# A change to a kernel

A Trainium2 kernel in raw Bass. Each change is traced through the code before it is run; then its result is given, and at the end why.

## The reference

~~~python
import numpy as np
import jax
import jax.numpy as jnp
def _softmax(x, axis=-1):
    return jax.nn.softmax(x, axis=axis)
def _gelu(x):
    return jax.nn.gelu(x, approximate=True)
def _silu(x):
    return jax.nn.silu(x)
def _sigmoid(x):
    return jax.nn.sigmoid(x)
def _layernorm(x, axis=-1, eps=1e-05):
    m = jnp.mean(x, axis=axis, keepdims=True)
    v = jnp.var(x, axis=axis, keepdims=True)
    return (x - m) / jnp.sqrt(v + eps)
def _scatter_add(tgt, idx, src, axis=0):
    return tgt.at[idx].add(src)
def _segment_sum(src, seg, n):
    return jax.ops.segment_sum(src, seg, n)
kernel_name = 'mk_adj_preln_d1_adj_r2_953be4'
def setup_inputs(seed: int=0):
    np.random.seed(seed)
    _w = jnp.asarray
    def _rec_inputs():
        import jax
        import jax.numpy as jnp
        _gk = jax.random.key(seed)
        x = -0.0005207 + 1.001 * jax.random.normal(jax.random.fold_in(_gk, 1), (8192, 128), jnp.float32)
        _a = jax.random.bernoulli(jax.random.fold_in(_gk, 2), 0.00195312, (8192, 8192))
        adj = _a.astype(jnp.int32)
        return (x, adj)
    x, adj = _rec_inputs()
    def _L0_gnn_setup():
        import jax, jax.numpy as jnp
        import numpy as np
        ALPHA = 0.2
        key = jax.random.key(seed)
        k1, k2, k3, k4 = jax.random.split(key, 4)
        N, Fin, Fout = (4096, 128, 128)
        h = jax.random.normal(k1, (N, Fin), dtype=jnp.float32)
        adj = jax.random.randint(k2, (N, N), 0, 2, dtype=jnp.int32)
        wlim = np.sqrt(6.0 / (Fin + Fout)).astype(np.float32)
        W = jax.random.uniform(k3, (Fin, Fout), dtype=jnp.float32, minval=-wlim, maxval=wlim)
        alim = np.sqrt(6.0 / (2 * Fout + 1)).astype(np.float32)
        a = jax.random.uniform(k4, (2 * Fout, 1), dtype=jnp.float32, minval=-alim, maxval=alim)
        return {'h': h, 'adj': adj, 'W': W, 'a': a}
    _L0_gnn_all = _L0_gnn_setup()
    _L0_gnn_in = {k: v for k, v in _L0_gnn_all.items() if k in ('W', 'a')}
    del _L0_gnn_all
    return {'x': x, 'adj': adj, 'L0_gnn_W': _L0_gnn_in['W'], 'L0_gnn_a': _L0_gnn_in['a']}
def reference(x, adj, L0_gnn_W, L0_gnn_a):
    import jax
    import jax.numpy as jnp
    def _L0_gnn_ref(h, adj, W, a):
        import jax, jax.numpy as jnp
        import numpy as np
        ALPHA = 0.2
        Fout = W.shape[1]
        Wh = h @ W
        a1, a2 = (a[:Fout, 0], a[Fout:, 0])
        f1 = Wh @ a1
        f2 = Wh @ a2
        e = jax.nn.leaky_relu(f1[:, None] + f2[None, :], negative_slope=ALPHA)
        e = jnp.where(adj == 0, -jnp.inf, e)
        attention = jax.nn.softmax(e, axis=1)
        h_prime = attention @ Wh
        return h_prime
    h = jnp.maximum(_layernorm(x, axis=-1), 0.0)
    x = x + _L0_gnn_ref(h, adj, L0_gnn_W, L0_gnn_a)
    return x
_drawn_inputs = setup_inputs
def setup_inputs(seed=0):
    import zlib
    import numpy as np
    out = dict(_drawn_inputs(seed))
    spreads = {}
    factors = {}
    for name, (base, spread) in spreads.items():
        noise = np.random.default_rng([zlib.crc32(name.encode()), seed]).standard_normal(out[name].shape)
        drawn = base * np.exp(spread * noise) if base else spread * noise
        out[name] = jnp.asarray(drawn.astype(out[name].dtype))
    for name, factor in factors.items():
        out[name] = (out[name] * factor).astype(out[name].dtype)
    return out
~~~

## The kernel

This version passes the check below. Parts that the changes do not touch are left out, as marked.

~~~python
import math
from contextlib import ExitStack
import concourse.bass as bass
from concourse import mybir
ALU = mybir.AluOpType
ACT = mybir.ActivationFunctionType
AX_X = mybir.AxisListType.X
F32 = mybir.dt.float32
F16 = mybir.dt.float16
BF16 = mybir.dt.bfloat16
U8 = mybir.dt.uint8
U16 = mybir.dt.uint16
I32 = mybir.dt.int32
P = 128
PACK = 4
BANK = 512
CHUNK = PACK * BANK
SLOPE = 0.2
EPS = 1e-5
LOW = 2048.0
NEG = 3.0e38
F2_LIMIT = 6.0
WH_LIMITS = (2.0 ** -8, 2.0 ** 6)
SCALE = 256.0
CAP = 32000.0
CUT = 1.0 - 2.0 ** -11
TOP = 512.0
NORM = 1.01
SECOND = 200.0
SPLIT = 256.0 / SECOND
ABOVE = 0.1
def gat_kernel(nc, x, adj, W, a, out):
    N, D = x.shape
    Fo = W.shape[1]
    NB = N // P
    NQ = NB // PACK
    NC = N // CHUNK
    KC = CHUNK // BANK
    UN = NC * KC
    GC = PACK * NC
    NW = 8
    MR = 4
    AHEAD = 6
    EARLY = 10
    HALF = PACK // 2
    E1 = Fo + 1
    WC = Fo + 2
    LOADS = [(0, 1), (1, 2), (2, 4), (4, 6), (6, 10), (10, 16)]
    BATCHES = [(0, 2), (2, 4), (4, 6), (6, 10), (10, 16)]
    CENTRED = 2
    STATS = {0: (6, 7), 1: (8, 9), 2: (10,), 3: (11, 12), 4: (13, 14), 5: (15,)}
    ROOTS = {0: 2, 2: 3, 6: 4}
    SECONDS = {0: (2,), 13: (16,), 14: (17, 18), 15: (19, 20, 21)}
    MIXES = {13: (15, 16), 14: (17, 18), 15: (19,)}
    PARTS = {0: (12,), 1: (13,), 2: (14, 15)}
    FIRSTS = {3: 4, 6: 5, 10: 6, 14: 7}
    HALVES = {4: 4, 7: 5, 11: 6, 15: 7}
    assert D == P and Fo == P and N % CHUNK == 0 and GC == NQ and UN == NQ and BATCHES[-1][1] == NQ
    def batch_of(g):
        return next(k for k, (lo, hi) in enumerate(BATCHES) if lo <= g < hi)
    with ExitStack() as ctx:
        def sb(name, shape, dt):
            return ctx.enter_context(nc.sbuf_tensor(name, shape, dt))
        def ps(name, shape, dt):
            return ctx.enter_context(nc.psum_tensor(name, shape, dt))
        def sem(name):
            return ctx.enter_context(nc.semaphore(name))
        xm = sb("xm", [P, NQ, BANK], F32)
        masks = sb("masks", [P, GC, CHUNK], U8)
        wh = sb("wh", [P, NB, WC], F32)
        pairs = sb("pairs", [P, NB, 2 * WC], F16)
        marks = sb("marks", [P, MR, CHUNK], U8)
        wt_ring = sb("wt_ring", [P, NW, BANK], F32)
        xn = sb("xn", [P, 2, BANK], F32)
        ht = sb("ht", [P, 2, BANK], F32)
        tmp = sb("tmp", [P, 2, PACK, E1], F32)
        fin = sb("fin", [P, PACK, 2 * E1], F32)
        ident = sb("ident", [P, P], F32)
        wx = sb("wx", [P, WC], F32)
        wt = sb("wt", [P, P], F32)
        a_sb = sb("a_sb", [P, 2], F32)
        a_row = sb("a_row", [2, P], F32)
        cst = sb("cst", [P, 3], F32)
        stats = sb("stats", [P, NB, 3], F32)
        small = sb("small", [P, 7, NB], F32)
        packed = sb("packed", [P, NB, 2], F32)
        low = sb("low", [P, 1], F32)
        lim = sb("lim", [P, 3], F32)
        glim = sb("glim", [P, 3], F32)
        gs = sb("gs", [P, 2], F32)
        flag = sb("flag", [P, 1], I32)
        e_next = sb("e_next", [P, PACK], F32)
        inv = sb("inv", [P, PACK], F32)
        gm = sb("gm", [P, PACK, 8], F32)
        acc = ps("acc", [P, 4, BANK], F32)
        stage = ps("stage", [P, 4, BANK], F32)
        s = {n: sem(n) for n in (
            "w_loaded", "a_loaded", *(f"x_loaded{k}" for k in range(len(LOADS))),
            "adj_loaded0", "adj_loaded1", "adj_loaded2", "adj_loaded3",
            "adj_second0", "adj_second1", "adj_second2", "adj_second3",
            *(f"first_loaded{u}" for u in range(UN)),
            "ident_zero", "ident_ready", "cst_ready", "rows_done", "out_stored", "x_again",
            "dve_step", "var_ready", "log_ready", "root_ready", "ln_ready", "xn_dve", "xn_pool", "xt_ready", "ht_ready", "whp_ready", "wh_first", "mean_ready", "wh_ready", "at_ready", "a_kept",
            "wtp_ready", "wt_ready", "wap_ready", "wx_ready", "norms_ready",
            "exps_ready", "packed_ready", "e_ready", "rowp_ready", "e_kept", "row_ready",
            "scaled_ready", "high_ready", "pair_ready",
            "second_ready", "mixed", "marked", "lows_scaled", "sums_ready", "inv_ready", "fin_scaled", "limits_ready", "limits_turned", "flag_ready",
            "transposed", "weighted", "used", "acc_done", "acc_free",
            "g_fin", "g_step", "g_shift", "g_probs", "g_tp", "g_t", "g_sums")}
        adj_loaded = [s[f"adj_loaded{c}"] for c in range(NC)]
        adj_second = [s[f"adj_second{c}"] for c in range(NC)]
        first_loaded = [s[f"first_loaded{k}"] for k in range(UN)]
        x_loaded = [s[f"x_loaded{k}"] for k in range(len(LOADS))]
        x_dram = x.rearrange("(q p s) d -> p q (s d)", p=P, s=PACK)
        out_dram = out.rearrange("(q p s) d -> p q (s d)", p=P, s=PACK)
        adj_dram = adj.rearrange("(q p s) (c k) -> q s c p k", p=P, s=PACK, k=CHUNK)
        adj_half = adj.rearrange("(q p s) (c k) -> q c p s k", p=P, s=PACK, k=CHUNK)
        adj_first = adj.rearrange("(q p s) (b k) -> q b p s k", p=P, s=PACK, k=BANK)
        words = masks.bitcast(F32)
        edges4 = masks.bitcast(I32)[:].rearrange("p (c h a) k -> p c h a k", h=2, a=2)
        twos = masks.bitcast(U16)[:].rearrange("p (c h a) k -> p c h a k", h=2, a=2)
        pairv = pairs[:].rearrange("p t (h c) -> p t h c", h=2)
        wtq = wt_ring[:].rearrange("p w (h k) -> p w h k", h=2)
        wtv = wt_ring.bitcast(F16)[:].rearrange("p w (r i h) -> p w r h i", r=PACK, h=2)
        exps = stage[:, 3, 256 - 2 * PACK:256].rearrange("p (r e) -> p r e", e=2)
        packedv = packed.bitcast(F16)[:].rearrange("p t (e h) -> p t e h", h=2)
        split = marks.bitcast(U16)
        squares = fin[:, 0, 0:P]
        row = pairs.bitcast(F32)[:].rearrange("p t c -> p (t c)")[:, 0:N]
        f2q = row.rearrange("p (q k s) -> p q s k", k=P, s=PACK)
        score, drop = (wt_ring[:, k * KC:(k + 1) * KC, :].rearrange("p w k -> p (w k)") for k in range(2))
        scoreq = score.rearrange("p (k i s) -> p k s i", i=P, s=PACK)
        probt = marks.bitcast(F32)
        block = ctx.enter_context(nc.Block())
        @block.sync
        def _(sp):
            def load_x(k):
                lo, hi = LOADS[k]
                sp.dma_start(xm[:, lo:hi, :], x_dram[:, lo:hi, :]).then_inc(x_loaded[k], 16)
            load_x(0)
            load_x(1)
            load_x(2)
            for k, part in ((3, 0), (4, 1), (5, 3)):
                sp.wait_ge(first_loaded[part], 16)
                load_x(k)
            with sp.Fori(0, NQ - 1) as q:
                sp.wait_ge(s["rows_done"], (q + 1) * PACK)
                sp.dma_start(out_dram[:, q, :], xm[:, q, :]).then_inc(s["out_stored"], 16)
            sp.wait_ge(s["flag_ready"], 1)
            fast = sp.value_load(flag[0:1, 0:1], min_val=0, max_val=1)
            for r in range(PACK):
                sp.wait_ge(s["rows_done"], NB - PACK + r + 1)
                sl = slice(r * P, (r + 1) * P)
                sp.dma_start(out_dram[:, NQ - 1, sl], xm[:, NQ - 1, sl]).then_inc(s["out_stored"], 16)
            sp.wait_ge(s["out_stored"], 16 * (NQ - 1 + PACK))
            with sp.If(fast):
                pass
            with sp.Else():
                sp.dma_start(xm[:], x_dram).then_inc(s["x_again"], 16)
                with sp.Fori(0, NQ) as q:
                    sp.wait_ge(s["rows_done"], NB + (q + 1) * PACK)
                    sp.dma_start(out_dram[:, q, :], xm[:, q, :]).then_inc(s["out_stored"], 16)
                sp.wait_ge(s["out_stored"], 16 * (2 * NQ - 1 + PACK))
        @block.gpsimd
        def _(pool):
            def load(q, c, r):
                nc.gpsimd.dma_start(masks[:, c * PACK + r, :], adj_dram[q, r, c]).then_inc(
                    adj_loaded[c] if r < 2 else adj_second[c], 16)
            def load_part(u):
                c, k = u // KC, u % KC
                nc.gpsimd.dma_start(masks[:, c * PACK:(c + 1) * PACK, k * BANK:(k + 1) * BANK],
                                    adj_first[0, u]).then_inc(first_loaded[u], 16)
            load_part(0)
            load_part(1)
            nc.gpsimd.memset(ident[:], 0.0).then_inc(s["ident_zero"], 1)
            pool.wait_ge(s["ident_zero"], 1)
            nc.gpsimd.affine_select(out=ident[:], in_=ident[:], compare_op=ALU.not_equal, fill=1.0, base=0,
                                    pattern=[[-1, P]], channel_multiplier=1).then_inc(s["ident_ready"], 1)
            for u in range(2, EARLY):
                load_part(u)
            def mix(u):
                c, k = u // KC % NC, u % KC
                if u < UN:
                    pool.wait_ge(first_loaded[u], 16)
                elif k == 0:
                    pool.wait_ge(adj_loaded[c], u // UN * 16)
                pool.wait_ge(s["second_ready"], u + 1)
                sl = slice(k * P, (k + 1) * P)
                nc.gpsimd.tensor_tensor(edges4[:, c, 0, :, sl], edges4[:, c, 0, :, sl], edges4[:, c, 1, :, sl],
                                        ALU.add).then_inc(s["mixed"], 1)
            def normalise(g):
                pool.wait_ge(s["ln_ready"], batch_of(g))
                pool.wait_ge(s["xt_ready"], g - 1)
                for r in range(PACK):
                    t = g * PACK + r
                    ins = nc.gpsimd.tensor_scalar(xn[:, g % 2, r * P:(r + 1) * P], xm[:, g, r * P:(r + 1) * P],
                                                  small[:, 5, t:t + 1], small[:, 6, t:t + 1], ALU.mult, ALU.add)
                ins.then_inc(s["xn_pool"], 1)
            def load_half(q, c, h):
                at = c * PACK + HALF * h
                nc.gpsimd.dma_start(masks[:, at:at + HALF, :], adj_half[q, c, :, HALF * h:HALF * (h + 1), :]
                                    ).then_inc(adj_second[c] if h else adj_loaded[c], 16)
            def load_second(n):
                pool.wait_ge(s["mixed"], (n - NC + 1) * KC)
                load_half(n // NC, n % NC, 1)
            def load_first(n):
                pool.wait_ge(s["transposed"], (n - NC + 1) * KC)
                load_half(n // NC, n % NC, 0)
            def scaled(g):
                pool.wait_ge(s["exps_ready"], g + 1)
                nc.gpsimd.tensor_tensor(tmp[:, g % 2, :, 0:Fo], wh[:, g * PACK:(g + 1) * PACK, 0:Fo],
                                        tmp[:, g % 2, :, Fo:E1].to_broadcast([P, PACK, Fo]), ALU.mult
                                        ).then_inc(s["scaled_ready"], 1)
            def sums(q):
                pool.wait_ge(s["acc_free"], (q + 1) * PACK)
                nc.gpsimd.tensor_scalar(fin[:, :, E1:2 * E1], fin[:, :, E1:2 * E1], 1.0 / LOW, None, ALU.mult
                                        ).then_inc(s["lows_scaled"], 1)
                pool.wait_ge(s["lows_scaled"], q + 1)
                nc.gpsimd.tensor_tensor(fin[:, :, 0:E1], fin[:, :, 0:E1], fin[:, :, E1:2 * E1], ALU.add
                                        ).then_inc(s["sums_ready"], 1)
            def outputs(q):
                pool.wait_ge(s["fin_scaled"], q + 1)
                y = xm[:, q, :].rearrange("p (r k) -> p r k", r=PACK)
                nc.gpsimd.tensor_tensor(y, fin[:, :, 0:Fo], y, ALU.add).then_inc(s["rows_done"], PACK)
            mix(0)
            scaled(0)
            normalise(2)
            normalise(3)
            mix(1)
            scaled(1)
            load_part(EARLY)
            load_part(EARLY + 1)
            for b in range(UN):
                for u in MIXES.get(b, (b + 2,)):
                    mix(u)
                if b + 4 < NQ:
                    normalise(b + 4)
                if b + 2 < NQ:
                    scaled(b + 2)
                for u in PARTS.get(b, ()):
                    load_part(u)
                if b in FIRSTS:
                    load_first(FIRSTS[b])
                if b in HALVES:
                    load_second(HALVES[b])
            load_second(2 * NC)
            for n in range(NC - 1, NQ * NC - 2):
# ... lines 248 to 257 left out
            outputs(NQ - 2)
            pool.wait_ge(s["flag_ready"], 1)
            fast = pool.value_load(flag[0:1, 0:1], min_val=0, max_val=1)
            with pool.If(fast):
                pass
            with pool.Else():
                pool.wait_ge(s["transposed"], NQ * UN)
                for n in range(GC):
                    load(0, n // PACK, n % PACK)
                with pool.Fori(1, NQ) as q:
                    for c in range(NC):
                        for r in range(PACK):
                            pool.wait_ge(s["g_shift"], (q - 1) * GC + c * PACK + r + 1)
                            load(q, c, r)
        @block.tensor
        def _(pe):
            def x_transposes(g):
                if g < CENTRED:
                    pe.wait_ge(s["xn_dve"], g + 1)
                else:
                    pe.wait_ge(s["xn_pool"], g - CENTRED + 1)
                if g:
                    pe.wait_ge(s["ht_ready"], g)
                for r in range(PACK):
                    mm = nc.tensor.transpose(stage[:, 2, r * P:(r + 1) * P], xn[:, g % 2, r * P:(r + 1) * P], ident[:])
                mm.then_inc(s["xt_ready"], 1)
# ... lines 284 to 300 left out
            def spread(bank, first=False):
                for r in range(PACK):
                    column = packed[:, r, 0:1] if first else e_next[:, r:r + 1]
                    mm = nc.tensor.transpose(stage[:, bank, r * P:(r + 1) * P], column.to_broadcast([P, P]), ident[:])
                mm.then_inc(s["rowp_ready"], 1)
            def transposes(b, u):
                c, kk = b // KC, b % KC
                pe.wait_ge(s["mixed"], u + 1)
                for r in range(2):
                    mm = nc.tensor.transpose(stage[:, 0, r * P:(r + 1) * P], words[:, c * PACK + r, kk * P:(kk + 1) * P],
                                             ident[:])
                mm.then_inc(s["transposed"], 1)
            def product(b, r, k):
                w, t = (b * PACK + k) % NW, b * PACK + k
                st, end = b == 0 and k == 0, b == UN - 1 and k == PACK - 1
                def high():
                    return nc.tensor.matmul(acc[:, r, 0:2 * E1], wtv[:, w, r, 1, :], pairv[:, t, :, 0:E1],
                                            start=st, stop=end)
                def lower():
                    return nc.tensor.matmul(acc[:, r, 0:E1], wtv[:, w, r, 0, :], pairv[:, t, 0, 0:E1],
                                            start=False, stop=False)
                if end:
# ... lines 323 to 331 left out
            def unit(u, b, q):
                pe.wait_ge(s["weighted"], u * PACK + PACK)
                for r in range(PACK):
                    if b == 0:
                        pe.wait_ge(s["acc_free"], q * PACK - PACK + r + 1)
                    for k in range(PACK):
                        product(b, r, k)
# ... lines 339 to 407 left out
                    for k in range(3):
                        mm = nc.tensor.matmul(stage[0:1, 3, k * P:(k + 1) * P], lim[:, k:k + 1], ident[:],
                                              start=(k == 0), stop=(k == 2), skip_group_check=True)
                    mm.then_inc(s["limits_turned"], 1)
            pe.wait_ge(s["flag_ready"], 1)
            fast = pe.value_load(flag[0:1, 0:1], min_val=0, max_val=1)
            with pe.If(fast):
                pass
            with pe.Else():
                pe.wait_ge(s["rows_done"], NB)
                pe.wait_ge(s["weighted"], NQ * UN * PACK)
                for q in range(NQ):
                    if q >= 4:
                        pe.wait_ge(s["row_ready"], q - 3)
                    for r in range(PACK):
                        t = q * PACK + r
                        mm = nc.tensor.transpose(acc[:, q % 4, r * P:(r + 1) * P],
                                                 wh[:, t, E1:WC].to_broadcast([P, P]), ident[:])
                    mm.then_inc(s["rowp_ready"], 1)
                pe.wait_ge(s["row_ready"], NQ)
                with pe.Fori(0, NQ) as q:
                    for n in range(GC):
                        c, at = n // PACK, q * GC + n
                        pe.wait_ge(s["g_probs"], at + 1)
                        for k in range(KC):
                            for r in range(PACK):
                                mm = nc.tensor.transpose(stage[:, k, r * P:(r + 1) * P], scoreq[:, k, r, :], ident[:])
                            mm.then_inc(s["g_tp"], 1)
                        for k in range(KC):
                            pe.wait_ge(s["g_t"], at * KC + k + 1)
                            for r in range(PACK):
                                mm = nc.tensor.matmul(acc[:, 0, 0:Fo], probt[:, k, r * P:(r + 1) * P],
                                                      wh[:, (c * KC + k) * PACK + r, 0:Fo],
                                                      start=(k == 0 and r == 0),
                                                      stop=(k == KC - 1 and r == PACK - 1))
                        mm.then_inc(s["g_sums"], 1)
        @block.scalar
        def _(act):
            def relu(g):
                act.wait_ge(s["xt_ready"], g + 1)
                if g >= 2:
                    act.wait_ge(s["whp_ready"], 2 * (g - 1))
                nc.scalar.activation(ht[:, g % 2, :], stage[:, 2, :], ACT.Relu).then_inc(s["ht_ready"], 1)
            def keep(g, h):
                act.wait_ge(s["whp_ready"], 2 * g + h + 1)
                t = g * PACK + 2 * h
                nc.scalar.activation(wh[:, t:t + 2, :],
                                     stage[:, 3, :].rearrange("p (r c) -> p r c", r=2)[:, :, 0:WC], ACT.Copy
                                     ).then_inc(s["wh_ready"], 1)
            def keep_scaled(h):
                act.wait_ge(s["whp_ready"], 2 + h + 1)
                fresh = acc[:, 1, :] if h else stage[:, 3, :]
                for r in range(2):
                    t = PACK + 2 * h + r
                    mm = nc.scalar.activation(wh[:, t, :], fresh[:, r * 256:r * 256 + WC], ACT.Identity,
                                              scale=small[:, 5, t:t + 1])
                mm.then_inc(s["wh_ready"], 1)
            def exponentials(g):
                if g == 0:
                    act.wait_ge(s["cst_ready"], 3)
                if g == 0:
                    act.wait_ge(s["wh_first"], 2)
                else:
                    act.wait_ge(s["wh_ready"], 2 * g)
                if g >= 2:
                    act.wait_ge(s["pair_ready"], g - 1)
                sl = slice(g * PACK, (g + 1) * PACK)
                nc.scalar.activation(exps, wh[:, sl, Fo:WC], ACT.Exp, scale=1.0 - SLOPE, bias=cst[:, 0:1])
                nc.scalar.activation(tmp[:, g % 2, :, Fo:E1], wh[:, sl, E1:WC], ACT.Exp, scale=-1.0,
                                     bias=cst[:, 1:2]).then_inc(s["exps_ready"], 1)
            def unpack(u, b, first=False):
                act.wait_ge(s["transposed"], u + 1)
                if not first or b >= MR:
                    act.wait_ge(s["weighted"], (u + 1 - MR) * PACK)
                nc.scalar.activation(split[:, b % MR, :].rearrange("p (s w) -> p s w", s=PACK),
                                     stage[:, 0, 0:BANK // 2].bitcast(U8).rearrange("p (w s) -> p s w", s=PACK),
                                     ACT.Copy, scale=SPLIT, bias=ABOVE).then_inc(s["marked"], 1)
            def keep_e(q, bank):
                act.wait_ge(s["rowp_ready"], q + 1)
                act.wait_ge(s["weighted"], (q - 1) * UN * PACK)
                nc.scalar.activation(stage[:, bank, :], stage[:, 3, :], ACT.Copy).then_inc(s["e_kept"], 1)
            def second(q, b):
                c, k = b // KC, b % KC
                if isinstance(q, int) and q == 0:
                    act.wait_ge(first_loaded[b], 16)
                elif k == 0:
                    act.wait_ge(adj_second[c], q * 16)
                sl = slice(k * BANK // 2, (k + 1) * BANK // 2)
                nc.scalar.activation(twos[:, c, 1, :, sl], twos[:, c, 1, :, sl], ACT.Copy, scale=SECOND
                                     ).then_inc(s["second_ready"], 1)
            def steady(q, b, more=True):
                unpack(q * UN + b, b)
                if more:
                    second(q + (b + AHEAD) // UN, (b + AHEAD) % UN)
            def evacuate(q):
                act.wait_ge(s["rows_done"], q * PACK)
                for r in range(PACK):
                    if r < PACK - 1:
                        act.wait_ge(s["acc_done"], q * (PACK - 1) + r + 1)
                    else:
                        act.wait_ge(s["used"], (q + 1) * UN)
                    nc.scalar.activation(fin[:, r, :], acc[:, r, 0:2 * E1], ACT.Copy).then_inc(s["acc_free"], 1)
            def divided(q):
                act.wait_ge(s["inv_ready"], q + 1)
                for r in range(PACK):
                    mm = nc.scalar.activation(fin[:, r, 0:Fo], fin[:, r, 0:Fo], ACT.Identity, scale=inv[:, r:r + 1])
                mm.then_inc(s["fin_scaled"], 1)
            def high_part(g):
                act.wait_ge(s["scaled_ready"], g + 1)
                nc.scalar.activation(pairv[:, g * PACK:(g + 1) * PACK, 0, 0:E1], tmp[:, g % 2],
                                     ACT.Copy, scale=1.0 / LOW).then_inc(s["high_ready"], 1)
            def root(k):
                sl = slice(BATCHES[k][0] * PACK, BATCHES[k][1] * PACK)
                if k == 0:
                    act.wait_ge(s["cst_ready"], 3)
                if k == 0:
                    act.wait_ge(s["mean_ready"], CENTRED)
                else:
                    act.wait_ge(s["var_ready"], k)
                nc.scalar.activation(small[:, 4, sl], stats[:, sl, 2], ACT.Ln, scale=1.0 / D, bias=cst[:, 2:3]
                                     ).then_inc(s["log_ready"], 1)
                act.wait_ge(s["log_ready"], k + 1)
                nc.scalar.activation(small[:, 3, sl], small[:, 4, sl], ACT.Exp, scale=-0.5
                                     ).then_inc(s["root_ready"], 1)
            act.dma_start(wx[:, 0:Fo], W).then_inc(s["w_loaded"], 16)
# ... lines 533 to 541 left out
            relu(0)
            root(0)
            second(0, 0)
            exponentials(0)
            relu(1)
            root(1)
            unpack(0, 0, first=True)
            high_part(0)
# ... lines 550 to 555 left out
            for b in range(UN):
# ... lines 557 to 560 left out
                if b in ROOTS and b > 0:
                    root(ROOTS[b])
                for u in SECONDS.get(b, (b + 3,)):
                    second(u // UN, u % UN)
                if b == 0:
                    root(ROOTS[b])
                if b + 3 < NQ:
                    relu(b + 3)
# ... lines 569 to 581 left out
            def group(q, bank):
                for b in range(2, UN):
                    steady(q, b)
                    if b == 6:
                        keep_e(q + 1, bank)
                    if b == 8:
                        divided(q - 1)
                steady(q + 1, 0)
                steady(q + 1, 1)
                evacuate(q)
# ... lines 592 to 596 left out
                if b == 8:
                    divided(NQ - 2)
            act.wait_ge(s["rows_done"], (NQ - 1) * PACK)
            for r in range(PACK):
                if r < PACK - 1:
                    act.wait_ge(s["acc_done"], (NQ - 1) * (PACK - 1) + r + 1)
                else:
                    act.wait_ge(s["used"], NQ * UN)
                nc.scalar.activation(fin[:, r, E1:2 * E1], acc[:, r, E1:2 * E1], ACT.Copy, scale=1.0 / LOW
                                     ).then_inc(s["acc_free"], 1)
            act.wait_ge(s["flag_ready"], 1)
            fast = act.value_load(flag[0:1, 0:1], min_val=0, max_val=1)
            with act.If(fast):
                pass
            with act.Else():
                act.wait_ge(s["weighted"], NQ * UN * PACK)
                for q in range(NQ):
                    act.wait_ge(s["rowp_ready"], NQ + q + 1)
                    nc.scalar.activation(f2q[:, q], acc[:, q % 4, :].rearrange("p (s k) -> p s k", k=P), ACT.Copy,
                                         scale=-1.0).then_inc(s["row_ready"], 1)
                with act.Fori(0, NQ) as q:
                    for n in range(GC):
                        at, r = q * GC + n, n % PACK
                        act.wait_ge(s["g_shift"], at + 1)
                        nc.scalar.activation(score, score, ACT.Exp, bias=gm[:, r, 2:3], accum_out=gm[:, r, 4:5])
                        nc.scalar.activation(gm[:, r, 5:6], gm[:, r, 3:4], ACT.Exp).then_inc(s["g_probs"], 1)
                        for k in range(KC):
                            act.wait_ge(s["g_tp"], at * KC + k + 1)
                            nc.scalar.activation(probt[:, k, :], stage[:, k, :], ACT.Copy).then_inc(s["g_t"], 1)
        @block.vector
        def _(dve):
            steps = [0]
            def then(ins):
                steps[0] += 1
                ins.then_inc(s["dve_step"], 1)
                dve.wait_ge(s["dve_step"], steps[0])
            def statistics(g):
                for k, (lo, hi) in enumerate(LOADS):
                    if lo == g:
                        dve.wait_ge(x_loaded[k], 16)
                for r in range(0, PACK, 2):
                    t = g * PACK + r
                    ins = nc.vector.bn_stats(stats[:, t:t + 2, :].rearrange("p r c -> p (r c)"),
                                             xm[:, g, r * P:(r + 2) * P].rearrange("p (r k) -> p k r", r=2))
                if g < CENTRED:
                    ins.then_inc(s["mean_ready"], 1)
                elif any(hi == g + 1 for lo, hi in BATCHES):
                    ins.then_inc(s["var_ready"], 1)
            def inverses(k):
                sl = slice(BATCHES[k][0] * PACK, BATCHES[k][1] * PACK)
                both, root, square, rstd, shift = (small[:, n, sl] for n in (1, 3, 4, 5, 6))
                if k == 0:
                    dve.wait_ge(s["mean_ready"], CENTRED)
                else:
                    dve.wait_ge(s["var_ready"], k)
                nc.vector.tensor_scalar(both, stats[:, sl, 2], 1.0 / D, EPS, ALU.mult, ALU.add)
                dve.wait_ge(s["root_ready"], k + 1)
                then(nc.vector.tensor_tensor(square, root, root, ALU.mult))
                then(nc.vector.scalar_tensor_tensor(out=square, in0=square, scalar=-0.5, in1=both,
                                                    op0=ALU.mult, op1=ALU.mult))
                then(nc.vector.scalar_tensor_tensor(out=rstd, in0=square, scalar=1.5, in1=root,
                                                    op0=ALU.add, op1=ALU.mult))
                if BATCHES[k][1] <= CENTRED:
                    return
                nc.vector.scalar_tensor_tensor(out=shift, in0=stats[:, sl, 1], scalar=-1.0, in1=rstd,
                                               op0=ALU.mult, op1=ALU.mult).then_inc(s["ln_ready"], 1)
            def centre(g):
                dve.wait_ge(s["mean_ready"], g + 1)
                for r in range(PACK):
                    t = g * PACK + r
                    ins = nc.vector.tensor_scalar(xn[:, g % 2, r * P:(r + 1) * P], xm[:, g, r * P:(r + 1) * P],
                                                  stats[:, t, 1:2], None, ALU.subtract)
                ins.then_inc(s["xn_dve"], 1)
            def keep_scaled(h):
                dve.wait_ge(s["whp_ready"], h + 1)
                fresh = acc[:, 0, :] if h else stage[:, 3, :]
                rstd = small[:, 5, 2 * h:2 * h + 2].rearrange("p (r o) -> p r o", o=1)
                nc.vector.tensor_tensor(wh[:, 2 * h:2 * h + 2, :],
                                        fresh.rearrange("p (r c) -> p r c", r=2)[:, :, 0:WC],
                                        rstd.to_broadcast([P, 2, WC]), ALU.mult).then_inc(s["wh_first"], 1)
            def pack(g):
                dve.wait_ge(s["exps_ready"], g + 1)
                sl = slice(g * PACK, (g + 1) * PACK)
                then(nc.vector.tensor_scalar(packedv[:, sl, :, 1], exps, CAP, CUT, ALU.min, ALU.mult))
                nc.vector.scalar_tensor_tensor(out=packedv[:, sl, :, 0], in0=exps, scalar=CAP,
                                               in1=packedv[:, sl, :, 1], op0=ALU.min, op1=ALU.subtract
                                               ).then_inc(s["packed_ready"], 1)
            def low_part(g):
                dve.wait_ge(s["high_ready"], g + 1)
                sl = slice(g * PACK, (g + 1) * PACK)
                nc.vector.scalar_tensor_tensor(out=pairv[:, sl, 1, 0:E1], in0=pairv[:, sl, 0, 0:E1],
                                               scalar=-LOW, in1=tmp[:, g % 2], op0=ALU.mult,
                                               op1=ALU.add).then_inc(s["pair_ready"], 1)
            def weights(bank, b, blocks=range(PACK)):
                edges = marks[:, b % MR, :].rearrange("p (s w h) -> p s h w", s=PACK, h=2)
                e_row = stage[:, bank, :].rearrange("p (h k) -> p h k", h=2)
                for k in blocks:
                    t = b * PACK + k
                    nc.vector.scalar_tensor_tensor(out=wtq[:, t % NW], in0=e_row,
                                                   scalar=packed[:, t, 1:2], in1=edges[:, k],
                                                   op0=ALU.max, op1=ALU.mult).then_inc(s["weighted"], 1)
            def first_weights(b):
                dve.wait_ge(s["packed_ready"], b + 1)
                if b == 0:
                    dve.wait_ge(s["rowp_ready"], 1)
                dve.wait_ge(s["marked"], b + 1)
                if b >= 2:
                    dve.wait_ge(s["used"], b - 1)
                weights(1, b, range(0, HALF))
                if b == 0:
                    low_part(b)
                elif b - 1 in ROOTS and b > 1:
                    inverses(ROOTS[b - 1])
                weights(1, b, range(HALF, PACK))
                if b > 0:
                    low_part(b)
            def next_group(q):
                dve.wait_ge(s["rowp_ready"], q)
                nc.vector.tensor_copy(e_next[:], packed[:, bass.ds(q * PACK, PACK), 0]).then_inc(s["e_ready"], 1)
            nc.vector.memset(cst[:, 0:1], float(math.log(SCALE))).then_inc(s["cst_ready"], 1)
            nc.vector.memset(cst[:, 1:2], float(math.log(TOP * LOW) - F2_LIMIT)).then_inc(s["cst_ready"], 1)
            nc.vector.memset(cst[:, 2:3], EPS).then_inc(s["cst_ready"], 1)
            statistics(0)
            centre(0)
            dve.wait_ge(s["wap_ready"], 1)
            nc.vector.tensor_copy(wx[:, Fo:E1], stage[:, 1, 0:1]).then_inc(s["wx_ready"], 1)
            nc.vector.tensor_scalar(wx[:, E1:WC], stage[:, 1, 1:2], -1.0, None, ALU.mult).then_inc(s["wx_ready"], 1)
            statistics(1)
            centre(1)
# ... lines 726 to 746 left out
            def check():
                dve.wait_ge(s["limits_turned"], 1)
                square_limits = [v * v / (NORM * D) for v in WH_LIMITS]
                then(nc.vector.reduce_max(glim[0:1, :], stage[0:1, 3, 0:3 * P].rearrange("p (k i) -> p k i", k=3), AX_X))
                then(nc.vector.tensor_scalar(gs[0:1, 0:1], glim[0:1, 0:1], glim[0:1, 1:2], F2_LIMIT, ALU.max, ALU.is_le))
                then(nc.vector.tensor_scalar(gs[0:1, 1:2], glim[0:1, 2:3], square_limits[1], gs[0:1, 0:1],
                                             ALU.is_le, ALU.mult))
                nc.vector.tensor_scalar(flag[0:1, :], glim[0:1, 2:3], square_limits[0], gs[0:1, 1:2],
                                        ALU.is_ge, ALU.mult).then_inc(s["flag_ready"], 1)
            def rows(q, bank, more=True):
                dve.wait_ge(s["e_kept"], q)
# ... lines 758 to 770 left out
            nc.vector.reduce_max(lim[:, 0:1], f2, AX_X)
            then(nc.vector.tensor_reduce(low[:], f2, AX_X, ALU.min))
            nc.vector.tensor_scalar(lim[:, 1:2], low[:], -1.0, None, ALU.mult).then_inc(s["limits_ready"], 1)
            with dve.Fori(0, (NQ - 2) // 2) as p:
                rows(p * 2 + 1, 2)
# ... lines 776 to 778 left out
            for r in range(PACK):
                dve.wait_ge(s["acc_free"], q * PACK + r + 1)
                then(nc.vector.tensor_tensor(fin[:, r, 0:E1], acc[:, r, 0:E1], fin[:, r, E1:2 * E1], ALU.add))
                then(nc.vector.reciprocal(inv[:, r:r + 1], fin[:, r, Fo:E1]))
                o = xm[:, q, r * P:(r + 1) * P]
                nc.vector.scalar_tensor_tensor(out=o, in0=fin[:, r, 0:Fo], scalar=inv[:, r:r + 1], in1=o,
                                               op0=ALU.mult, op1=ALU.add).then_inc(s["rows_done"], 1)
            dve.wait_ge(s["flag_ready"], 1)
            fast = dve.value_load(flag[0:1, 0:1], min_val=0, max_val=1)
            with dve.If(fast):
                pass
            with dve.Else():
                dve.wait_ge(s["row_ready"], NQ)
                dve.wait_ge(s["x_again"], 16)
                GS = 8
                with dve.Fori(0, NQ) as q:
# ... lines 795 to 798 left out
                    for n in range(GC):
                        c, r, at = n // PACK, n % PACK, q * GC + n
                        t = q * PACK + r
                        f1t = wh[:, bass.ds(t, 1), Fo:E1].rearrange("p o c -> p (o c)")
                        sl = slice(c * CHUNK, (c + 1) * CHUNK)
                        m_run, m_new, shift, gap = (gm[:, r, k:k + 1] for k in (0, 1, 2, 3))
                        part, scale, total, valid = (gm[:, r, k:k + 1] for k in (4, 5, 6, 7))
                        loaded = adj_loaded[c] if r < 2 else adj_second[c]
                        dve.wait_ge(loaded, (NQ + 1) * 16 + q * 2 * 16)
                        nc.vector.tensor_scalar(drop, masks[:, n, :], 1.0, NEG, ALU.subtract, ALU.mult)
                        nc.vector.tensor_scalar(score, row[:, sl], f1t, None, ALU.add).then_inc(s["g_step"], 1)
                        dve.wait_ge(s["g_step"], at * GS + 1)
                        nc.vector.scalar_tensor_tensor(out=score, in0=score, scalar=SLOPE, in1=score,
                                                       op0=ALU.mult, op1=ALU.max).then_inc(s["g_step"], 1)
                        dve.wait_ge(s["g_step"], at * GS + 2)
                        nc.vector.tensor_tensor(score, score, drop, ALU.add).then_inc(s["g_step"], 1)
                        dve.wait_ge(s["g_step"], at * GS + 3)
                        nc.vector.reduce_max(m_new, score, AX_X).then_inc(s["g_step"], 1)
                        dve.wait_ge(s["g_step"], at * GS + 4)
                        nc.vector.tensor_tensor(m_new, m_new, m_run, ALU.max).then_inc(s["g_step"], 1)
                        dve.wait_ge(s["g_step"], at * GS + 5)
                        nc.vector.tensor_scalar(shift, m_new, -1.0, None, ALU.mult)
                        nc.vector.tensor_tensor(gap, m_run, m_new, ALU.subtract).then_inc(s["g_step"], 1)
                        dve.wait_ge(s["g_step"], at * GS + 6)
                        nc.vector.tensor_copy(m_run, m_new).then_inc(s["g_shift"], 1)
                        dve.wait_ge(s["g_shift"], at + 1)
                        nc.vector.tensor_scalar(valid, m_run, -NEG / 2, None, ALU.is_gt).then_inc(s["g_step"], 1)
                        dve.wait_ge(s["g_probs"], at + 1)
                        nc.vector.tensor_scalar(total, total, scale, part, ALU.mult, ALU.add)
                        dve.wait_ge(s["g_sums"], at + 1)
                        nc.vector.scalar_tensor_tensor(out=fin[:, r, 0:Fo], in0=fin[:, r, 0:Fo], scalar=scale,
                                                       in1=acc[:, 0, 0:Fo], op0=ALU.mult, op1=ALU.add
                                                       ).then_inc(s["g_step"], 1)
                        dve.wait_ge(s["g_step"], at * GS + 8)
                    nc.vector.tensor_tensor(inv[:], gm[:, :, 6], gm[:, :, 7], ALU.mult).then_inc(s["g_fin"], 1)
                    dve.wait_ge(s["g_fin"], q * 3 + 2)
                    nc.vector.reciprocal(inv[:], inv[:])
                    nc.vector.tensor_tensor(fin[:, :, 0:Fo], fin[:, :, 0:Fo],
                                            gm[:, :, 7:8].to_broadcast([P, PACK, Fo]), ALU.mult
                                            ).then_inc(s["g_fin"], 1)
                    dve.wait_ge(s["g_fin"], q * 3 + 3)
                    for r in range(PACK):
                        y = xm[:, bass.ds(q, 1), r * P:(r + 1) * P].rearrange("p o d -> p (o d)")
                        nc.vector.scalar_tensor_tensor(out=y, in0=fin[:, r, 0:Fo], scalar=inv[:, r:r + 1], in1=y,
                                                       op0=ALU.mult, op1=ALU.add).then_inc(s["rows_done"], 1)
                    dve.wait_ge(s["rows_done"], NB + q * PACK + PACK)
_INS = ["x", "adj", "L0_gnn_W", "L0_gnn_a"]
def kernel(**inputs):
# ... lines 847 to 852 left out
    for name in _INS:
        v = _np.ascontiguousarray(inputs[name])
        arrays[f"in_{name}_dram"] = v
        args.append(nc.dram_tensor(f"in_{name}_dram", v.shape, _mybir.dt.from_np(v.dtype), kind="ExternalInput").ap())
    shape = inputs["x"].shape
    args.append(nc.dram_tensor("out_0_dram", shape, _mybir.dt.float32, kind="ExternalOutput").ap())
    gat_kernel(nc, *args)
    r = _run(nc, [arrays], core_ids=[0])
    return r.results[0]["out_0_dram"]
~~~

## The check

Each version is built for the chip and then run in the instruction-level simulator with its race detector on. The run must end, and the outputs must be finite and agree with the reference within bounds. A version can fail by a data race, a semaphore race, a deadlock, NaN or inf, wrong values, a read of memory that it has not written, or a refusal by the build. The simulator fills memory that was never written with NaN and refuses most reads of bytes that still belong to an earlier tile. The race detector takes semaphore waits and drains, with what follows from them, as order. Queue order serves between TensorE's matmuls and transposes, except in the row-tile case below; on another engine it does not order a compute instruction's write after an earlier compute instruction's read, whatever the distance. It also counts as data races, when nothing orders them, two engines on one PSUM bank and 32-partition quadrant, reads included; two matmuls from different row tiles of one tiling mode into one bank and quadrant; and two Pool instructions in which different Q7 cores both read or both write the same 16 partitions, the cores being counted from each operand's start partition. A wait on an engine's compute instruction covers its earlier compute instructions. Most reads of SBUF or PSUM bytes last written under another tensor's name are refused, padding included.

## Change 1, to the kernel above

~~~diff
--- before.py
+++ after.py
@@ -82,7 +82,7 @@
         a_row = sb("a_row", [2, P], F32)
         cst = sb("cst", [P, 3], F32)
         stats = sb("stats", [P, NB, 3], F32)
-        small = sb("small", [P, 7, NB], F32)
+        small = sb("small", [P, 6, NB], F32)
         packed = sb("packed", [P, NB, 2], F32)
         low = sb("low", [P, 1], F32)
         lim = sb("lim", [P, 3], F32)
@@ -189,12 +189,12 @@
                 nc.gpsimd.tensor_tensor(edges4[:, c, 0, :, sl], edges4[:, c, 0, :, sl], edges4[:, c, 1, :, sl],
                                         ALU.add).then_inc(s["mixed"], 1)
             def normalise(g):
-                pool.wait_ge(s["ln_ready"], batch_of(g))
+                pool.wait_ge(s["ln_ready"], batch_of(g) + 1)
                 pool.wait_ge(s["xt_ready"], g - 1)
                 for r in range(PACK):
                     t = g * PACK + r
                     ins = nc.gpsimd.tensor_scalar(xn[:, g % 2, r * P:(r + 1) * P], xm[:, g, r * P:(r + 1) * P],
-                                                  small[:, 5, t:t + 1], small[:, 6, t:t + 1], ALU.mult, ALU.add)
+                                                  stats[:, t, 1:2], small[:, 5, t:t + 1], ALU.subtract, ALU.mult)
                 ins.then_inc(s["xn_pool"], 1)
             def load_half(q, c, h):
                 at = c * PACK + HALF * h
@@ -644,7 +644,7 @@
                     ins.then_inc(s["var_ready"], 1)
             def inverses(k):
                 sl = slice(BATCHES[k][0] * PACK, BATCHES[k][1] * PACK)
-                both, root, square, rstd, shift = (small[:, n, sl] for n in (1, 3, 4, 5, 6))
+                both, root, square, rstd = (small[:, n, sl] for n in (1, 3, 4, 5))
                 if k == 0:
                     dve.wait_ge(s["mean_ready"], CENTRED)
                 else:
@@ -654,12 +654,8 @@
                 then(nc.vector.tensor_tensor(square, root, root, ALU.mult))
                 then(nc.vector.scalar_tensor_tensor(out=square, in0=square, scalar=-0.5, in1=both,
                                                     op0=ALU.mult, op1=ALU.mult))
-                then(nc.vector.scalar_tensor_tensor(out=rstd, in0=square, scalar=1.5, in1=root,
-                                                    op0=ALU.add, op1=ALU.mult))
-                if BATCHES[k][1] <= CENTRED:
-                    return
-                nc.vector.scalar_tensor_tensor(out=shift, in0=stats[:, sl, 1], scalar=-1.0, in1=rstd,
-                                               op0=ALU.mult, op1=ALU.mult).then_inc(s["ln_ready"], 1)
+                nc.vector.scalar_tensor_tensor(out=rstd, in0=square, scalar=1.5, in1=root,
+                                               op0=ALU.add, op1=ALU.mult).then_inc(s["ln_ready"], 1)
             def centre(g):
                 dve.wait_ge(s["mean_ready"], g + 1)
                 for r in range(PACK):
~~~

### Trace

1. The diff, in order.
 - `small` shrinks from `[P, 7, NB]` to `[P, 6, NB]` (NB = 64, so 256 bytes per partition less).
 - `normalise` (Pool) waits for `ln_ready` at `batch_of(g) + 1`.
 - `normalise` takes scalars `stats[:, t, 1:2]` and `small[:, 5, t:t + 1]`, with subtract then mult.
 - `inverses` (DVE) unpacks four slices and no longer names index 6.
 - `inverses` issues the `rstd` instruction with `.then_inc(s["ln_ready"], 1)` in place of `then(...)`. The early return for batch 0 and the `shift` instruction go.

2. Size and indices of `small`. The printed uses are 1, 3, 4 and 5, all below 6. Index 6 was used only by `shift` and by the old `normalise`, and both are gone. The allocation shrinks, so space is no concern.

3. Does the new `ln_ready` numbering agree on both sides? `inverses(0)` used to return before any increment, so batch k gave value k. Now batch 0 gives 1, batch 1 gives 2 and batch 4 gives 5. `normalise(2)` has `batch_of(2)` = 1 and waits for 2. `normalise(6)` has batch 3 and waits for 4. `normalise(15)` has batch 4 and waits for 5. Only DVE increments it, in batch order, so each threshold names one instruction and there is no lost or ambiguous count.

4. Are the new Pool operands right? `bn_stats` writes `stats[:, t:t + 2, :]`, and `centre` already subtracts `stats[:, t, 1:2]` as the mean. `(x - mean) * rstd` equals the old `x * rstd + (-mean * rstd)`. Both scalars are F32 `[P, 1]` operands in SBUF. The `bn_stats` that wrote them is earlier on DVE than the awaited `rstd`, and a wait on an engine's compute instruction covers its earlier compute instructions. The mean columns are not rewritten later by any printed line. For batches 1 to 4 the Pool read of `rstd` is behind the increment carried by its own writer. That consumer is closed.

5. What waits left with the removed text? The old `then(rstd)` incremented `dve_step` and made DVE wait for it, before the return for k = 0 and before `shift` for k > 0. For k > 0 the DVE reader of `rstd`, `shift`, has gone too. The `steps` counter in `then` is a Python count, so dropping one call per batch renumbers later waits consistently: each `inverses` now has two `then` steps, for the `square` product and its update. The `both` instruction is covered by the first of them, and the last `square` write by the second, before `rstd` reads it.

6. Who else reads index 5? For k = 0 the slice is columns 0:8, groups 0 and 1. DVE's `keep_scaled(h)` forms `rstd = small[:, 5, 2 * h:2 * h + 2]`: columns 0:2 for h = 0 and 2:4 for h = 1. Its only printed wait is `dve.wait_ge(s["whp_ready"], h + 1)`. ACT's `keep_scaled` reads columns 4 to 7 as `scale=small[:, 5, t:t + 1]`.

7. Could `whp_ready` carry the order? It comes from the products of `ht` and `wx`. `ht` group 0 comes from `relu(0)`, which waits for `xt_ready` 1. That comes from the transposes behind `xn_dve` 1, which `centre(0)` raises. `centre(0)` subtracts only the mean and never reads `rstd`. The `wx` copies are also before `statistics(1)`. `inverses(0)` waits for `mean_ready` at 2, which `statistics(1)` supplies, so it follows those. Nothing printed on the path to `whp_ready` 1 depends on the `rstd` write; it deliberately applies the scale afterwards.

8. Could another DVE wait stand between `inverses(0)` and `keep_scaled(0)`? Lines 726 to 746, which hold these calls, are left out. A later `inverses(1)` would have `then` waits covering `rstd`, but it waits for `root_ready` 2. ACT issues `root(1)` only after `exponentials(0)`, which waits for `wh_first` 2, and that is both DVE `keep_scaled` calls. So `inverses(1)` must follow them. `pack(0)` also has a `then`, but it waits for `exps_ready` 1, which again needs `wh_first` 2. `statistics` and `centre` wait only on loads and on `mean_ready`, whose second increment predates `inverses(0)`. No printed helper that fits in the gap waits for the `rstd` write.

9. Does DVE's queue order serve? The Trainium skill, in its VectorE page, states that the DRAIN does not make a same-engine read after write safe without a semaphore. The check also takes only waits and drains as order here. With h = 0, the write of `small[:, 5, 0:8]` and the read of `small[:, 5, 0:2]` stand unordered. The `ln_ready` increment is there, but no printed DVE line waits for it.

10. ACT's read of columns 4 to 7: its order after `rstd` would come through `whp_ready` 3, whose TensorE side is partly left out. If TensorE awaits `wh_first` before reusing `stage[:, 3]`, that covers `rstd` as an earlier DVE instruction. This stays undecided and is not needed.

11. Weighing. The numbering, operands and arithmetic hold and no cycle appears. Batch 0 loses the wait between the writer of `rstd` and the DVE reader in `keep_scaled`, and that gap is met at the start on every schedule unless a left-out line waits there. Values might come out right or be stale, but the race detector reports the unordered pair first. The forecast is a data race on `small[:, 5, 0:4]`.

Verdict before the run: it fails with a data race (chance of passing: 9 in 100).

### Result

The version failed with a data race.

~~~text
RaceCondition: Single-core race (core 0)
READ(small) without proper synchronization with prior op WRITE(small) which is DVE instruction #21, but this READ is only synchronized with DVE instructions through #20.
Prior Instruction I-5680 : DVE TensorScalarPtr wait:S[dve_step]>=2 out=[dt.float32@small_set+320:[[384, 128], [1, 8]]] in=[dt.float32@small_set+256:[[384, 128], [1, 8]], 1.5, dt.float32@small_set+192:[[384, 128], [1, 8]]] op0=AluOpType.add reverse0=False op1=AluOpType.mult reverse1=False apply_transpose=False is_tensor_scalar_addr=False is_scalar_tensor_tensor=True is_tensor_tensor_scan=False negate_second_output=False  update:S[ln_ready]++1
Current Instruction I-5685 : DVE TensorTensor wait:S[whp_ready]>=1 out=[dt.float32@wh_set:[[8320, 128], [1, 260]]] in=[dt.float32@stage_set+1536:[[2048, 128], [256, 2], [1, 130]], dt.float32@small_set+320:[[384, 128], [1, 2], [0, 130]]] op=AluOpType.mult  update:S[wh_first]++1
~~~

## Trying a fix

Step 9 found it. DVE instruction #21, I-5680, writes `rstd` at `small` byte 320 (index 5) and raises `ln_ready`; I-5685 in `keep_scaled(0)` reads there behind only `whp_ready` 1, synchronized through #20. The reader needs `ln_ready` 1, which costs other batches no wait.

~~~diff
--- before.py
+++ after.py
@@ -665,4 +665,5 @@
                 ins.then_inc(s["xn_dve"], 1)
             def keep_scaled(h):
+                dve.wait_ge(s["ln_ready"], 1)
                 dve.wait_ge(s["whp_ready"], h + 1)
                 fresh = acc[:, 0, :] if h else stage[:, 3, :]
~~~

The wait counts the increment carried by the `rstd` write of batch 0, which stands earlier on DVE, so it closes the race without a cycle. Later `ln_ready` increments follow it on DVE. ACT's read of columns 4 to 7 likely follows `wh_first`, as before the change. What remains is a left-out reader of `small`, or a second race on Pool's new operands that the first one hid; both look unlikely. Chance of passing: 91 in 100.

The patched version passed the check.

The pass confirms that one `ln_ready` wait on DVE is enough for the check and that the race hid no second fault that the check finds; the patched version was not run on a chip. The patch cures the race and gives up no part of the change. The wait could also stand at the end of `inverses` for `k == 0`. "byte 320" is false: the offset counts four-byte elements, 5 × 64. For ACT's read the try rested on left-out lines.

## Why change 1 failed

The deciding rule is the check's: only waits and drains, with what follows from them, order two DVE instructions. Before the change, `then(...)` on the `rstd` write made DVE wait for that write before the early return. The Trainium skill's VectorE page agrees that a same-engine read after write needs a semaphore, but adds that one intervening DVE instruction removes the stale read. The calls between are left out, so harm on a chip is unclear.

The trace in hindsight. The forecast was right, by the true cause; steps 6, 7 and 9 decided it and hold. The message confirms step 5's two `then` steps (`wait:S[dve_step]>=2`) and step 6's columns 0:2 for h = 0. Step 8 rested on left-out lines for the gap between `inverses(0)` and `keep_scaled(0)`; the failing run settles that no covering wait stands there. Step 10 left ACT's read of columns 4 to 7 open: the patched version passed with no wait added there, so the check finds that read ordered, likely through TensorE's left-out lines. The pass also supports the renumbering in step 3 and the arithmetic in step 4.

To carry over. When a self-waiting increment on a VectorE write is replaced by a plain increment on another semaphore, list every later reader and writer of those bytes, on the same engine too, and check that each is ordered after the write, by a wait for the new semaphore, by a wait for something that follows it, or by a drain.
